# A change to a kernel

A Trainium2 kernel in raw Bass. Each change is traced through the code before it is run; then its result is given, and at the end why.

## The inputs

From the reference program:

~~~python
kernel_name = 'mk_flamingo_gated_d1_seqx_r4_38d104'
~~~

The reference program's inputs, by name, type and shape:

~~~text
x: float32 [32, 128, 512]
ctx_2048: float32 [32, 128, 512]
mask_BxS2_bk0: bool [32, 128]
g_xattn: float32 [1]
g_ffn: float32 [1]
L0_ffn_w_gate: float32 [512, 2048]
L0_ffn_w_up: float32 [512, 2048]
L0_ffn_w_down: float32 [2048, 512]
~~~

## The kernel

This version passes the check below. Parts that the changes do not touch are left out, as marked.

~~~python
from contextlib import ExitStack
import concourse.bass as bass
from concourse import mybir
F32 = mybir.dt.float32
F32R = mybir.dt.float32r
BF16 = mybir.dt.bfloat16
U8 = mybir.dt.uint8
ALU = mybir.AluOpType
ACT = mybir.ActivationFunctionType
AX = mybir.AxisListType
P = 128
B, S, D = 32, 128, 512
M = 128
I = 2048
KC = D // P
GROUP = 4
PASSES = I // (P * GROUP)
IQ = I // PASSES
ROWS = 512
TILES = ROWS // P
BLOCKS = B * S // ROWS
EPS = 1e-5
SCALE = float(D) ** -0.5
BIG = 1e30
RING = 8
LAST_LAG = 7
CONVERT = {1: (0,), 2: (1,), 3: (2, 3)}
VALID = {1: (0,), 2: (1,), 3: (2, 3)}
KEEP = {0: (2, ALU.is_ge, 2.0), 1: (0, ALU.is_ge, 1.0), 2: (1, ALU.is_le, 0.0), 3: (3, ALU.is_le, 1.0)}
PAIR = {(0, 1): 0, (2, 3): 1, (1, 3): 2, (0, 2): 3, (1, 2): 4, (0, 3): 5}
def wait(engine, semaphore, value):
    if not isinstance(value, int) or value > 0:
        engine.wait_ge(semaphore, value)
def wait_apart(engine, semaphore, value, started):
    engine.wait_ge(started, 1)
    wait(engine, semaphore, value)
def flamingo_gated(nc, x, ctx, mask, g_xattn, g_ffn, w_gate, w_up, w_down, out):
    xnT_dram = nc.dram_tensor("xnT_scratch", [BLOCKS, P, KC, ROWS], F32).ap()
    gate_view = w_gate.rearrange("(c p) i -> p c i", p=P)
    up_view = w_up.rearrange("(c p) i -> p c i", p=P)
    down_view = w_down.rearrange("(q p j) n -> q p (j n)", p=P, j=GROUP)
    out_view = out.rearrange("b s d -> s b d")
    whole = ExitStack()
    with whole:
        def sb(name, shape, dtype, scope=whole):
            return scope.enter_context(nc.sbuf_tensor(name, shape, dtype))
        def sem(name, scope=whole):
            return scope.enter_context(nc.semaphore(name))
        rows = sb("rows", [P, B * D], F32)
        gu_hi = sb("gu_hi", [P, 2, GROUP, KC, P], F32R)
        gu_lo = sb("gu_lo", [P, 2, GROUP, KC, P], F32R)
        dn_hi = sb("dn_hi", [P, GROUP, D], F32R)
        dn_lo = sb("dn_lo", [P, GROUP, D], F32R)
        gu_raw = sb("gu_raw", [P, 2, KC, IQ], F32)
        dn_raw = gu_raw[:, 0]
        x_raw = sb("x_raw", [P, KC, ROWS], F32)
        ffn_gate = sb("ffn_gate", [P, 1], F32)
        x_loaded, x_hi_done, x_lo_done = sem("x_loaded"), sem("x_hi_done"), sem("x_lo_done")
        x1nT_free = [sem(f"x1nT_free{t}") for t in range(TILES)]
        gate_raw_loaded, up_raw_loaded, dn_raw_loaded = sem("gate_raw_loaded"), sem("up_raw_loaded"), sem("dn_raw_loaded")
        gu_hi_done, gu_lo_done = sem("gu_hi_done"), sem("gu_lo_done")
        dn_hi_done, dn_lo_done = sem("dn_hi_done"), sem("dn_lo_done")
        def gu_raw_of(g, j):
            return gu_raw[:, g, :, j:IQ:GROUP]
        def split_gu_hi(act, q, j):
            act.wait_ge(gate_raw_loaded, 16 * (q + 1))
            act.wait_ge(up_raw_loaded, 16 * (q + 1))
            for g in range(2):
                nc.scalar.activation(gu_hi[:, g, j], gu_raw_of(g, j), ACT.Copy).then_inc(gu_hi_done, 1)
        def split_gu_lo(engine, instructions, q, j, which=range(2)):
            for g in which:
                engine.wait_ge(gu_hi_done, 2 * GROUP * q + 2 * j + g + 1)
                instructions.tensor_tensor(gu_lo[:, g, j], gu_raw_of(g, j), gu_hi[:, g, j].bitcast(F32),
                                        ALU.subtract).then_inc(gu_lo_done, 1)
        def split_dn_hi(act, q, j):
            act.wait_ge(dn_raw_loaded, 16 * (q + 1))
            nc.scalar.activation(dn_hi[:, j], dn_raw[:, j], ACT.Copy).then_inc(dn_hi_done, 1)
        def split_dn_lo(engine, instructions, q, j):
            engine.wait_ge(dn_hi_done, GROUP * q + j + 1)
            instructions.tensor_tensor(dn_lo[:, j], dn_raw[:, j], dn_hi[:, j].bitcast(F32),
                                    ALU.subtract).then_inc(dn_lo_done, 1)
        def split_first_x_hi(act, c):
            act.wait_ge(x_loaded, 16)
            nc.scalar.activation(dn_hi[:, c], x_raw[:, c], ACT.Copy).then_inc(x_hi_done, 1)
        def split_first_x_lo(dve, c):
            dve.wait_ge(x_hi_done, c + 1)
            nc.vector.tensor_tensor(dn_lo[:, c], x_raw[:, c], dn_hi[:, c].bitcast(F32),
                                    ALU.subtract).then_inc(x_lo_done, 1)
        attention(nc, sb, sem, x=x, ctx=ctx, mask=mask, g_xattn=g_xattn, g_ffn=g_ffn, rows=rows, gu_raw=gu_raw, ffn_gate=ffn_gate,
                  xnT_dram=xnT_dram, x_raw=x_raw, x_loaded=x_loaded, x1nT_free=x1nT_free, gate_view=gate_view,
                  up_view=up_view, gate_raw_loaded=gate_raw_loaded, up_raw_loaded=up_raw_loaded,
                  split_gu_hi=split_gu_hi, split_gu_lo=split_gu_lo, split_first_x_hi=split_first_x_hi,
                  split_first_x_lo=split_first_x_lo)
        feed_forward(nc, sb, sem, rows=rows, ffn_gate=ffn_gate, gu_raw=gu_raw, dn_raw=dn_raw, gu_hi=gu_hi, gu_lo=gu_lo, dn_hi=dn_hi,
                     dn_lo=dn_lo, xnT_dram=xnT_dram, out_view=out_view, x_raw=x_raw, x1nT_free=x1nT_free,
                     gate_view=gate_view, up_view=up_view, down_view=down_view, gate_raw_loaded=gate_raw_loaded,
                     up_raw_loaded=up_raw_loaded, dn_raw_loaded=dn_raw_loaded, gu_lo_done=gu_lo_done,
                     dn_lo_done=dn_lo_done, split_gu_hi=split_gu_hi, split_gu_lo=split_gu_lo, split_dn_hi=split_dn_hi,
                     split_dn_lo=split_dn_lo, split_first_x_lo=split_first_x_lo, x_loaded=x_loaded, x_hi_done=x_hi_done,
                     x_lo_done=x_lo_done)
def attention(nc, sb, sem, *, x, ctx, mask, g_xattn, g_ffn, rows, gu_raw, ffn_gate, xnT_dram, x_raw, x_loaded,
              x1nT_free, gate_view, up_view, gate_raw_loaded, up_raw_loaded, split_gu_hi, split_gu_lo,
              split_first_x_hi, split_first_x_lo):
    scope = ExitStack()
    with scope:
        def sbuf(name, shape, dtype=F32):
            return sb(name, shape, dtype, scope)
        def psum(name, shape):
            return scope.enter_context(nc.psum_tensor(name, shape, F32))
        def semaphore(name):
            return sem(name, scope)
# ... lines 112 to 115 left out
        xnT = sbuf("xnT", [P, 2, KC, P])
# ... lines 117 to 135 left out
        minus_half = sbuf("minus_half", [P, 1])
        xattn_gate = sbuf("xattn_gate", [P, 1])
        gates_in = sbuf("gates_in", [P, 2])
        valid = sbuf("valid", [P, B])
        gate_valid = sbuf("gate_valid", [P, B])
        ident = sbuf("ident", [P, P])
        ps_xT = psum("ps_xT", [P, KC, P])
        ps_cT = psum("ps_cT", [P, KC, P])
        ps_sc = [psum(f"ps_sc{i}", [P, 512]) for i in range(2)]
        ps_pT = psum("ps_pT", [P, 512])
        ps_av = [psum(f"ps_av{i}", [P, D]) for i in range(2)]
        ps_nT = psum("ps_nT", [P, KC, P])
        x_in_loaded = [semaphore(f"x_in_loaded{k}") for k in range(RING)]
        ctx_in_loaded = [semaphore(f"ctx_in_loaded{k}") for k in range(RING)]
        gates_loaded, mask_loaded = semaphore("gates_loaded"), semaphore("mask_loaded")
        neg_mean_done, shift_done = semaphore("neg_mean_done"), semaphore("shift_done")
        ident_set, ident_done, half_done = semaphore("ident_set"), semaphore("ident_done"), semaphore("half_done")
        gates_done, valid_done, gate_valid_done = semaphore("gates_done"), semaphore("valid_done"), semaphore("gate_valid_done")
        bn1_done, stats1_done = semaphore("bn1_done"), semaphore("stats1_done")
        bn2_done, stats2_done = semaphore("bn2_done"), semaphore("stats2_done")
        var_eps_done = [semaphore(f"var_eps{i}_done") for i in (1, 2)]
        rstd_done = [semaphore(f"rstd{i}_done") for i in (1, 2)]
        xn_done, x1n_done = semaphore("xn_done"), semaphore("x1n_done")
        xT_done, cT_done, xT_copied, cT_copied = (semaphore(n) for n in ("xT_done", "cT_done", "xT_copied", "cT_copied"))
        scores_done, neg_scores_done, neg_max_done = (
            semaphore(n) for n in ("scores_done", "neg_scores_done", "neg_max_done"))
        probs_done, pT_done, pT_copied = semaphore("probs_done"), semaphore("pT_done"), semaphore("pT_copied")
        av_done, x1_done = semaphore("av_done"), semaphore("x1_done")
        inv_sum_done, out_scale_done = semaphore("inv_sum_done"), semaphore("out_scale_done")
        nT_done, nT_copied = semaphore("nT_done"), semaphore("nT_copied")
        def slots(engine, slot):
            def at_of(it, k):
                def at(lag):
                    r, kk = it + (k - lag) // RING, (k - lag) % RING
                    if isinstance(r, int) and not 0 <= r < B // RING:
                        return None
                    return r, kk
                return at
            for k in range(RING):
                slot(at_of(0, k), 0, k)
            with engine.Fori(1, B // RING) as it:
                for k in range(RING):
                    slot(at_of(it, k), None, k)
            for k in range(LAST_LAG):
                slot(at_of(B // RING, k), B // RING, k)
        block = scope.enter_context(nc.Block())
        @block.sync
        def _(sp):
            def load(r, k):
                b = RING * r + k
                wait(sp, av_done, b - RING + 1)
                wait(sp, x1_done, b - RING + 1)
                sp.dma_start(x_in[:, k], x[bass.ds(b, 1)].rearrange("b s d -> (b s) d")).then_inc(x_in_loaded[k], 16)
                sp.dma_start(ctx_in[:, k], ctx[bass.ds(b, 1)].rearrange("b s d -> (b s) d")).then_inc(ctx_in_loaded[k], 16)
            def store(r, k):
                b = RING * r + k
                t = k % TILES
                sp.wait_ge(nT_copied, b + 1)
                sp.dma_start(xnT_dram[bass.ds(2 * r + k // TILES, 1), :, :, t * P:(t + 1) * P].rearrange("r p c n -> (r p) c n"),
                             x1nT[:, t]).then_inc(x1nT_free[t], 16)
            for k in range(RING):
                load(0, k)
                if k == 1:
                    sp.dma_start(mask_in, mask.rearrange("b m -> (b m)").rearrange("(a n) -> a n", a=1)
                                 .to_broadcast([P, B * M])).then_inc(mask_loaded, 16)
                    for n, g in enumerate((g_xattn, g_ffn)):
                        sp.dma_start(gates_in[:, n:n + 1], g.rearrange("(a n) -> a n", a=1)
                                     .to_broadcast([P, 1])).then_inc(gates_loaded, 16)
            ahead = 2
            for k in range(ahead):
                load(1, k)
            sp.dma_start(gu_raw[:, 0], gate_view[:, :, 0:IQ]).then_inc(gate_raw_loaded, 16)
            sp.dma_start(gu_raw[:, 1], up_view[:, :, 0:IQ]).then_inc(up_raw_loaded, 16)
            with sp.Fori(1, B // RING - 1) as r:
                for k in range(RING):
                    store(r - 1, k)
                    load(r + (k + ahead) // RING, (k + ahead) % RING)
            for k in range(RING):
                store(B // RING - 2, k)
                if k + ahead < RING:
                    load(B // RING - 1, k + ahead)
            for t in range(TILES):
                sp.wait_ge(x1nT_free[t], 16 * 2)
            sp.dma_start(x_raw[:].rearrange("p c n -> p (c n)"),
                         xnT_dram[0].rearrange("p c n -> p (c n)")).then_inc(x_loaded, 16)
            for k in range(RING):
                store(B // RING - 1, k)
        @block.gpsimd
        def _(pool):
            nc.gpsimd.memset(eps[:], EPS)
            nc.gpsimd.memset(minus_one[:], -1.0)
            nc.gpsimd.memset(minus_half[:], -0.5).then_inc(half_done, 1)
            nc.gpsimd.memset(ident[:], 0.0).then_inc(ident_set, 1)
            pool.wait_ge(ident_set, 1)
            nc.gpsimd.affine_select(out=ident[:], in_=ident[:], compare_op=ALU.not_equal, fill=1.0, base=0,
                                    pattern=[[-1, P]], channel_multiplier=1).then_inc(ident_done, 1)
            pool.wait_ge(half_done, 1)
            def inverse_deviation(which, k, b):
                pool.wait_ge((stats1_done, stats2_done)[which], b + 1)
                nc.gpsimd.tensor_tensor(var_eps[:, which, k:k + 1], bn_mv[:, which, k, 1:2], eps[:],
                                        ALU.add).then_inc(var_eps_done[which], 1)
                if which == 0:
                    nc.gpsimd.tensor_tensor(neg_mean[:, k:k + 1], bn_mv[:, 0, k, 0:1], minus_one[:],
                                            ALU.mult).then_inc(neg_mean_done, 1)
                pool.wait_ge(var_eps_done[which], b + 1)
                nc.gpsimd.tensor_tensor(rstd[:, which, k:k + 1], var_eps[:, which, k:k + 1], minus_half[:],
                                        ALU.pow).then_inc(rstd_done[which], 1)
            def slot(at, it, k0):
                if at(6) is not None:
                    r, k = at(6)
                    inverse_deviation(1, k, RING * r + k)
                if at(0) is not None:
                    r, k = at(0)
                    b = RING * r + k
                    inverse_deviation(0, k, b)
                    pool.wait_ge(neg_mean_done, b + 1)
                    pool.wait_ge(rstd_done[0], b + 1)
                    nc.gpsimd.tensor_tensor(neg_mean_rstd[:, k:k + 1], neg_mean[:, k:k + 1], rstd[:, 0, k:k + 1],
                                            ALU.mult).then_inc(shift_done, 1)
                if at(4) is not None:
                    r, k = at(4)
                    b = RING * r + k
                    pool.wait_ge(probs_done, b + 1)
                    nc.gpsimd.tensor_tensor(inv_sum[:, k:k + 1], prob_sum[:, k:k + 1], minus_one[:],
                                            ALU.pow).then_inc(inv_sum_done, 1)
                    if isinstance(b, int) and b == 0:
                        pool.wait_ge(gate_valid_done, 1)
                    wait_apart(pool, inv_sum_done, b + 1, half_done)
                    nc.gpsimd.tensor_tensor(out_scale[:, k:k + 1], inv_sum[:, k:k + 1], gate_valid[:, bass.ds(b, 1)],
                                            ALU.mult).then_inc(out_scale_done, 1)
                if it == B // RING and k0 == 5:
                    split_gu_lo(pool, nc.gpsimd, 0, 0, [0])
                if it == 0 and k0 in CONVERT:
                    pool.wait_ge(mask_loaded, 16)
                    for at_m in CONVERT[k0]:
                        part = slice(at_m * RING * M, (at_m + 1) * RING * M)
                        nc.gpsimd.tensor_scalar(mask_neg[:, part], mask_in[:, part], -BIG, BIG, ALU.mult,
                                                ALU.add).then_inc(x1nT_free[at_m], 16)
            slots(pool, slot)
        @block.scalar
        def _(act):
            def slot(at, it, k0):
                if at(1) is not None:
                    r, k = at(1)
                    b = RING * r + k
                    wait(act, scores_done, b - 1)
                    act.wait_ge(cT_done, b + 1)
                    nc.scalar.activation(ctxT[:, k % 2], ps_cT[:], ACT.Copy).then_inc(cT_copied, 1)
                    act.wait_ge(xT_done, b + 1)
                    nc.scalar.activation(xnT[:, k % 2], ps_xT[:], ACT.Copy).then_inc(xT_copied, 1)
                if at(3) is not None:
                    r, k = at(3)
                    b = RING * r + k
                    act.wait_ge(neg_max_done, b + 1)
                    wait(act, pT_done, b - 1)
                    nc.scalar.activation(probs[:, k % 2], neg_scores[:, k % 2], ACT.Exp, bias=neg_max[:, k:k + 1],
                                         scale=-1.0, accum_out=prob_sum[:, k:k + 1]).then_inc(probs_done, 1)
                if at(0) is not None:
                    r, k = at(0)
                    b = RING * r + k
                    wait(act, xT_done, b - 1)
                    act.wait_ge(shift_done, b + 1)
                    nc.scalar.activation(xn[:, k % 2], x_in[:, k], ACT.Identity, bias=neg_mean_rstd[:, k:k + 1],
                                         scale=rstd[:, 0, k:k + 1]).then_inc(xn_done, 1)
                if at(7) is not None:
                    r, k = at(7)
                    b = RING * r + k
                    t = k % TILES
                    act.wait_ge(x1nT_free[t], 16 * (2 * r + k // TILES + 1))
                    act.wait_ge(nT_done, b + 1)
                    nc.scalar.activation(x1nT[:, t], ps_nT[:], ACT.Copy).then_inc(nT_copied, 1)
                if at(3) is not None:
                    r, k = at(3)
                    b = RING * r + k
                    act.wait_ge(pT_done, b + 1)
                    wait(act, av_done, b - 1)
                    nc.scalar.activation(probsT[:, k % 2], ps_pT[:, 0:P], ACT.Copy).then_inc(pT_copied, 1)
                if it == 0 and k0 == 1:
                    act.wait_ge(gates_loaded, 32)
                    nc.scalar.activation(xattn_gate[:], gates_in[:, 0:1], ACT.Tanh).then_inc(gates_done, 1)
                    nc.scalar.activation(ffn_gate[:], gates_in[:, 1:2], ACT.Tanh).then_inc(gates_done, 1)
                if it == B // RING and k0 < GROUP:
                    split_gu_hi(act, 0, k0)
                if it == B // RING and 2 <= k0 < 2 + KC:
                    split_first_x_hi(act, k0 - 2)
            slots(act, slot)
        @block.vector
        def _(dve):
            def slot(at, it, k0):
                if at(0) is not None:
                    r, k = at(0)
# ... lines 327 to 343 left out
                if at(3) is not None:
                    r, k = at(3)
                    b = RING * r + k
                    wait(dve, probs_done, b - 1)
                    dve.wait_ge(scores_done, b + 1)
                    if isinstance(b, int) and b == 0:
# ... lines 350 to 364 left out
                    nc.vector.scalar_tensor_tensor(rows[:, bass.ds(b * D, D)], ps_av[k % 2][:], out_scale[:, k:k + 1],
                                                   x_in[:, k], ALU.mult, ALU.add).then_inc(x1_done, 1)
                if at(6) is not None:
                    r, k = at(6)
                    b = RING * r + k
                    wait(dve, nT_done, b - 1)
                    dve.wait_ge(rstd_done[1], b + 1)
                    nc.vector.tensor_scalar(x1n[:, k % 2], rows[:, bass.ds(b * D, D)], bn_mv[:, 1, k, 0:1],
                                            rstd[:, 1, k:k + 1], ALU.subtract, ALU.mult).then_inc(x1n_done, 1)
                if at(5) is not None:
                    r, k = at(5)
                    b = RING * r + k
                    wait_apart(dve, x1_done, b + 1, bn1_done)
                    nc.vector.bn_stats(bn6[:, 1, k % 2], rows[:, bass.ds(b * D, D)]).then_inc(bn2_done, 1)
                if it == 0 and k0 == 3:
                    dve.wait_ge(valid_done, TILES)
                    dve.wait_ge(gates_done, 1)
                    nc.vector.tensor_scalar(gate_valid[:], valid[:], xattn_gate[:], None, ALU.mult).then_inc(gate_valid_done, 1)
            slots(dve, slot)
            for c in range(KC // 2):
                split_first_x_lo(dve, c)
        @block.tensor
        def _(pe):
            pe.wait_ge(ident_done, 1)
            def slot(at, it, k0):
                if at(1) is not None:
                    r, k = at(1)
                    b = RING * r + k
                    pe.wait_ge(ctx_in_loaded[k], 16 * (r + 1))
                    wait(pe, cT_copied, b)
                    for c in range(KC):
                        last = nc.tensor.transpose(ps_cT[:, c], ctx_in[:, k, c * P:(c + 1) * P], ident[:])
                    last.then_inc(cT_done, 1)
                    pe.wait_ge(xn_done, b + 1)
                    wait(pe, xT_copied, b)
                    for c in range(KC):
                        last = nc.tensor.transpose(ps_xT[:, c], xn[:, k % 2, c * P:(c + 1) * P], ident[:])
                    last.then_inc(xT_done, 1)
                if at(2) is not None:
                    r, k = at(2)
                    b = RING * r + k
                    pe.wait_ge(xT_copied, b + 1)
                    pe.wait_ge(cT_copied, b + 1)
                    wait(pe, neg_scores_done, b - 1)
                    for c in range(KC):
                        last = nc.tensor.matmul(ps_sc[k % 2][:, 0:M], xnT[:, k % 2, c], ctxT[:, k % 2, c],
                                                start=(c == 0), stop=(c == KC - 1))
                    last.then_inc(scores_done, 1)
                if at(7) is not None:
                    r, k = at(7)
                    b = RING * r + k
                    pe.wait_ge(x1n_done, b + 1)
                    wait(pe, nT_copied, b)
                    for c in range(KC):
                        last = nc.tensor.transpose(ps_nT[:, c], x1n[:, k % 2, c * P:(c + 1) * P], ident[:])
                    last.then_inc(nT_done, 1)
                if at(4) is not None:
                    r, k = at(4)
                    b = RING * r + k
                    pe.wait_ge(pT_copied, b + 1)
                    wait(pe, x1_done, b - 1)
                    nc.tensor.matmul(ps_av[k % 2][:], probsT[:, k % 2], ctx_in[:, k], start=True,
                                     stop=True).then_inc(av_done, 1)
                if at(3) is not None:
                    r, k = at(3)
                    b = RING * r + k
                    pe.wait_ge(probs_done, b + 1)
                    wait(pe, pT_copied, b)
                    nc.tensor.transpose(ps_pT[:, 0:P], probs[:, k % 2], ident[:]).then_inc(pT_done, 1)
            slots(pe, slot)
def feed_forward(nc, sb, sem, *, rows, ffn_gate, gu_raw, dn_raw, gu_hi, gu_lo, dn_hi, dn_lo, xnT_dram, out_view, x_raw,
                 x1nT_free, gate_view, up_view, down_view, gate_raw_loaded, up_raw_loaded, dn_raw_loaded,
                 gu_lo_done, dn_lo_done, split_gu_hi, split_gu_lo, split_dn_hi, split_dn_lo,
                 split_first_x_lo, x_loaded, x_hi_done, x_lo_done):
    STEPS = PASSES * BLOCKS
    scope = ExitStack()
    with scope:
        def sbuf(name, shape, dtype=F32):
            return sb(name, shape, dtype, scope)
        def psum(name, shape):
            return scope.enter_context(nc.psum_tensor(name, shape, F32))
        def semaphore(name):
            return sem(name, scope)
        h_lo = sbuf("h_lo", [P, GROUP, ROWS], F32R)
        x_hi = sbuf("x_hi", [P, KC, ROWS], F32R)
        x_lo = sbuf("x_lo", [P, KC, ROWS], F32R)
        silu = sbuf("silu", [P, 2, ROWS])
        hidden = sbuf("hidden", [P, GROUP, ROWS])
        hidden_abs = sbuf("hidden_abs", [P, GROUP, ROWS])
        beats = sbuf("beats", [P, 6, ROWS], BF16)
        part = sbuf("part", [P, 4, ROWS], BF16)
        wins = sbuf("wins", [P, 4, ROWS], BF16)
        h_hi = sbuf("h_hi", [P, GROUP, ROWS], F32R)
        ps_gate = [psum(f"ps_gate{i}", [P, ROWS]) for i in range(2)]
        ps_up = [psum(f"ps_up{i}", [P, ROWS]) for i in range(2)]
        ps_y = [psum(f"ps_y{i}", [P, D]) for i in range(TILES)]
        gate_done, up_done, silu_done = semaphore("gate_done"), semaphore("up_done"), semaphore("silu_done")
        hidden_done, abs_done, beats_done = semaphore("hidden_done"), semaphore("abs_done"), semaphore("beats_done")
        part_done, wins_done, kept_done = semaphore("part_done"), semaphore("wins_done"), semaphore("kept_done")
        h_hi_done, h_lo_done = semaphore("h_hi_done"), semaphore("h_lo_done")
        y_done, y_added, stored = semaphore("y_done"), semaphore("y_added"), semaphore("stored")
        def steps(engine, step):
            step(0, 0, 0, first=True)
            with engine.Fori(0, PASSES - 1) as q:
                with engine.Fori(1, BLOCKS - 1) as r:
                    step(q * BLOCKS + r, q, r)
                step(q * BLOCKS + BLOCKS - 1, q, BLOCKS - 1, last=True)
                step(q * BLOCKS + BLOCKS, q + 1, 0, first=True)
            q = PASSES - 1
            with engine.Fori(1, BLOCKS - 1) as r:
                step(q * BLOCKS + r, q, r)
            step(q * BLOCKS + BLOCKS - 1, q, BLOCKS - 1)
        block = scope.enter_context(nc.Block())
        @block.sync
        def _(sp):
            def load_x(s, r):
                wait(sp, x_hi_done, KC * s)
                wait(sp, x_lo_done, KC * s)
                sp.dma_start(x_raw[:].rearrange("p c n -> p (c n)"),
                             xnT_dram[bass.ds(r, 1)].rearrange("r p c n -> (r p) (c n)")).then_inc(x_loaded, 16)
            def load_gu_raw(q):
                sp.wait_ge(dn_lo_done, GROUP * q)
                sp.dma_start(gu_raw[:, 0], gate_view[:, :, bass.ds(q * IQ, IQ)]).then_inc(gate_raw_loaded, 16)
                sp.dma_start(gu_raw[:, 1], up_view[:, :, bass.ds(q * IQ, IQ)]).then_inc(up_raw_loaded, 16)
            def store_block(s, r):
                sp.wait_ge(y_added, TILES * (s + 1))
                sp.dma_start(out_view[:, bass.ds(r * TILES, TILES), :],
                             rows[:, bass.ds(r * TILES * D, TILES * D)].rearrange("p (b d) -> p b d", d=D)
                             ).then_inc(stored, 16)
            for t in range(TILES):
                sp.wait_ge(x1nT_free[t], 16 * (1 + BLOCKS))
            sp.wait_ge(gu_lo_done, 2 * GROUP)
            sp.dma_start(dn_raw.rearrange("p c n -> p (c n)"), down_view[0]).then_inc(dn_raw_loaded, 16)
            with sp.Fori(0, PASSES - 1) as q:
                load_x(q * BLOCKS + 1, 1)
                load_gu_raw(q + 1)
                with sp.Fori(2, BLOCKS) as r:
                    load_x(q * BLOCKS + r, r)
                load_x(q * BLOCKS + BLOCKS, 0)
                sp.wait_ge(gu_lo_done, 2 * GROUP * (q + 2))
                sp.dma_start(dn_raw.rearrange("p c n -> p (c n)"),
                             down_view[bass.ds(q + 1, 1)].rearrange("q p n -> (q p) n")).then_inc(dn_raw_loaded, 16)
            base = (PASSES - 1) * BLOCKS
            load_x(base + 1, 1)
            with sp.Fori(2, BLOCKS) as r:
                load_x(base + r, r)
                store_block(base + r - 2, r - 2)
            store_block(STEPS - 2, BLOCKS - 2)
            for t in range(TILES):
                sp.wait_ge(y_added, TILES * (STEPS - 1) + t + 1)
                at = (BLOCKS - 1) * TILES + t
                sp.dma_start(out_view[:, at], rows[:, at * D:(at + 1) * D]).then_inc(stored, 16)
            sp.wait_ge(stored, 16 * (BLOCKS - 1 + TILES))
        def split_x_hi(act, s):
            act.wait_ge(x_loaded, 16 * (s + 1))
            if not isinstance(s, int) or s > 1:
                wait(act, up_done, GROUP * s)
            for c in range(KC):
                nc.scalar.activation(x_hi[:, c], x_raw[:, c], ACT.Copy).then_inc(x_hi_done, 1)
        def split_x_lo(dve, s):
            for c in range(KC):
                dve.wait_ge(x_hi_done, KC * s + c + 1)
                nc.vector.tensor_tensor(x_lo[:, c], x_raw[:, c], x_hi[:, c].bitcast(F32),
                                        ALU.subtract).then_inc(x_lo_done, 1)
        @block.gpsimd
        def _(pool):
            split_gu_lo(pool, nc.gpsimd, 0, 0, [1])
            for j in range(1, GROUP):
                split_gu_lo(pool, nc.gpsimd, 0, j)
            for j in range(GROUP):
                split_dn_lo(pool, nc.gpsimd, 0, j)
        @block.scalar
        def _(act):
            def step(s, q, r, first=False, last=False):
                very_first, very_last = (isinstance(s, int) and s == n for n in (0, STEPS - 1))
                for j in range(GROUP):
                    n = GROUP * s + j
                    act.wait_ge(gate_done, n + 1)
                    wait(act, hidden_done, n - 1)
                    nc.scalar.activation(silu[:, j % 2], ps_gate[j % 2][:], ACT.Silu).then_inc(silu_done, 1)
                    act.wait_ge(hidden_done, n + 1)
                    nc.scalar.activation(hidden_abs[:, j], hidden[:, j], ACT.Abs).then_inc(abs_done, 1)
                    if last:
                        split_gu_hi(act, q + 1, j)
                    if very_first and j == 1:
                        split_x_hi(act, 1)
                if very_last:
                    wait(act, up_done, GROUP * STEPS)
                elif not very_first:
                    split_x_hi(act, s + 1)
                    wait(act, y_done, TILES * s)
                for j in range(GROUP):
                    act.wait_ge(kept_done, GROUP * s + j + 1)
                    nc.scalar.activation((x_hi if very_last else h_hi)[:, j], hidden[:, j],
                                         ACT.Copy).then_inc(h_hi_done, 1)
                if first:
                    if very_first:
                        act.wait_ge(up_done, GROUP)
                    for j in range(GROUP):
                        split_dn_hi(act, q, j)
            steps(act, step)
        @block.vector
        def _(dve):
            def compare(s, i, j):
                dve.wait_ge(abs_done, GROUP * s + j + 1)
                return nc.vector.tensor_tensor(beats[:, PAIR[i, j]], hidden_abs[:, i], hidden_abs[:, j], ALU.is_ge)
            def add_y(s, r, tiles=range(TILES)):
                for t in tiles:
                    dve.wait_ge(y_done, TILES * s + t + 1)
                    row = rows[:, bass.ds((TILES * r + t) * D, D)]
                    nc.vector.scalar_tensor_tensor(row, ps_y[t][:], ffn_gate[:], row, ALU.mult,
                                                   ALU.add).then_inc(y_added, 1)
            def step(s, q, r, first=False, last=False):
                very_first, very_last = (isinstance(s, int) and s == n for n in (0, STEPS - 1))
                for j in range(GROUP):
                    n = GROUP * s + j
                    wait(dve, h_lo_done, n - GROUP + 1)
                    dve.wait_ge(silu_done, n + 1)
                    dve.wait_ge(up_done, n + 1)
                    nc.vector.tensor_tensor(hidden[:, j], ps_up[j % 2][:], silu[:, j % 2], ALU.mult).then_inc(hidden_done, 1)
                    for i in range(j - 1):
                        compare(s, i, j - 1)
                    if last:
                        split_gu_lo(dve, nc.vector, q + 1, j)
                    if very_first and j == 1:
                        split_x_lo(dve, 1)
                if not very_first and not very_last:
                    split_x_lo(dve, s + 1)
                for i in range(GROUP - 1):
                    compared = compare(s, i, GROUP - 1)
                compared.then_inc(beats_done, 1)
                dve.wait_ge(beats_done, s + 1)
                nc.vector.tensor_tensor(part[:, 0:2], beats[:, 2:4], beats[:, 0:2], ALU.subtract)
                nc.vector.tensor_tensor(part[:, 2], beats[:, PAIR[0, 1]], beats[:, PAIR[0, 2]], ALU.add)
                nc.vector.tensor_tensor(part[:, 3], beats[:, PAIR[1, 3]], beats[:, PAIR[2, 3]], ALU.add).then_inc(part_done, 1)
                dve.wait_ge(part_done, s + 1)
                nc.vector.tensor_tensor(wins[:, 0:2], part[:, 0:2],
                                        beats[:, PAIR[1, 2]:PAIR[1, 2] + 1].to_broadcast([P, 2, ROWS]), ALU.add)
                nc.vector.tensor_tensor(wins[:, 2:4], part[:, 2:4],
                                        beats[:, PAIR[0, 3]:PAIR[0, 3] + 1].to_broadcast([P, 2, ROWS]),
                                        ALU.add).then_inc(wins_done, 1)
                dve.wait_ge(wins_done, s + 1)
                for j in range(GROUP):
                    at, test, bound = KEEP[j]
                    nc.vector.scalar_tensor_tensor(hidden[:, j], wins[:, at], bound, hidden[:, j], test,
                                                   ALU.mult).then_inc(kept_done, 1)
                def take_lower_parts(hi, lo):
                    for j in range(GROUP):
                        dve.wait_ge(h_hi_done, GROUP * s + j + 1)
                        nc.vector.tensor_tensor(lo[:, j], hidden[:, j], hi[:, j].bitcast(F32),
                                                ALU.subtract).then_inc(h_lo_done, 1)
                if very_last:
                    add_y(s - 1, r - 1, [0])
                    take_lower_parts(x_hi, x_lo)
                    add_y(s - 1, r - 1, range(1, TILES))
                else:
                    if not very_first:
                        add_y(s - 1, BLOCKS - 1 if first else r - 1)
                    take_lower_parts(h_hi, h_lo)
                if first and not very_first:
                    for j in range(GROUP):
                        split_dn_lo(dve, nc.vector, q, j)
            for c in range(KC // 2, KC):
                split_first_x_lo(dve, c)
            steps(dve, step)
            add_y(STEPS - 1, BLOCKS - 1)
        @block.tensor
        def _(pe):
            def three_products(bank, a_hi, a_lo, b_hi, b_lo, start, stop):
                nc.tensor.matmul(bank, a_hi, b_hi, start=start, stop=False)
                nc.tensor.matmul(bank, a_hi, b_lo, start=False, stop=False)
                return nc.tensor.matmul(bank, a_lo, b_hi, start=False, stop=stop)
            def gate_up(s, q=None, b_hi=x_hi, b_lo=x_lo):
                for j in range(GROUP):
                    n = GROUP * s + j
                    if q is not None:
                        pe.wait_ge(gu_lo_done, 2 * GROUP * q + 2 * j + 1)
                    wait(pe, silu_done, n - 1)
                    for c in range(KC):
                        if j == 0:
                            pe.wait_ge(x_lo_done, KC * s + c + 1)
                        last = three_products(ps_gate[j % 2][:], gu_hi[:, 0, j, c], gu_lo[:, 0, j, c],
                                              b_hi[:, c], b_lo[:, c], c == 0, c == KC - 1)
                    last.then_inc(gate_done, 1)
                    if q is not None:
                        pe.wait_ge(gu_lo_done, 2 * GROUP * q + 2 * j + 2)
                    wait(pe, hidden_done, n - 1)
                    for c in range(KC):
                        last = three_products(ps_up[j % 2][:], gu_hi[:, 1, j, c], gu_lo[:, 1, j, c],
                                              b_hi[:, c], b_lo[:, c], c == 0, c == KC - 1)
                    last.then_inc(up_done, 1)
            def down(s, q=None, hi=h_hi, lo=h_lo):
                if q is not None:
                    pe.wait_ge(dn_lo_done, GROUP * (q + 1))
                for t in range(TILES):
                    if hi is x_hi:
                        pe.wait_ge(y_added, TILES * (s - 1) + t + 1)
                    for j in range(GROUP):
                        if t == 0:
                            pe.wait_ge(h_lo_done, GROUP * s + j + 1)
                        at = slice(t * P, (t + 1) * P)
                        last = three_products(ps_y[t][:], hi[:, j, at], lo[:, j, at], dn_hi[:, j], dn_lo[:, j],
                                              j == 0, j == GROUP - 1)
                    last.then_inc(y_done, 1)
            def step(s, q, r, first=False, last=False):
                if isinstance(s, int) and s == 0:
                    gate_up(0, 0, dn_hi, dn_lo)
                    return
                gate_up(s, q if first else None)
                if not first:
                    down(s - 1, q if not isinstance(r, int) or r == 1 else None)
                else:
                    down(s - 1)
            steps(pe, step)
            down(STEPS - 1, hi=x_hi, lo=x_lo)
INS = ["x", "ctx_2048", "mask_BxS2_bk0", "g_xattn", "g_ffn", "L0_ffn_w_gate", "L0_ffn_w_up", "L0_ffn_w_down"]
def kernel(**inputs):
# ... lines 682 to 686 left out
    for name in INS:
        a = np.ascontiguousarray(inputs[name])
        arrays[f"in_{name}"] = a
        args.append(nc.dram_tensor(f"in_{name}", a.shape, mybir.dt.from_np(a.dtype), kind="ExternalInput").ap())
    args.append(nc.dram_tensor("out_rows", (B, S, D), F32, kind="ExternalOutput").ap())
# ... lines 692 to 695 left out
~~~

## The check

Each version is built for the chip and then run in the instruction-level simulator with its race detector on. The run must end, and the outputs must be finite and agree with the reference within bounds. A version can fail by a data race, a semaphore race, a deadlock, NaN or inf, wrong values, a read of memory that it has not written, or a refusal by the build. The simulator fills memory that was never written with NaN and refuses most reads of bytes that still belong to an earlier tile. The race detector takes semaphore waits and drains, with what follows from them, as order. Queue order serves between TensorE's matmuls and transposes, except in the row-tile case below; on another engine it does not order a compute instruction's write after an earlier compute instruction's read, whatever the distance. It also counts as data races, when nothing orders them, two engines on one PSUM bank and 32-partition quadrant, reads included; two matmuls from different row tiles of one tiling mode into one bank and quadrant; and two Pool instructions in which different Q7 cores both read or both write the same 16 partitions, the cores being counted from each operand's start partition. A wait on an engine's compute instruction covers its earlier compute instructions. Most reads of SBUF or PSUM bytes last written under another tensor's name are refused, padding included.

## Change 1, to the kernel above

~~~diff
--- before.py
+++ after.py
@@ -26,6 +26,8 @@
 LAST_LAG = 7
 CONVERT = {1: (0,), 2: (1,), 3: (2, 3)}
 VALID = {1: (0,), 2: (1,), 3: (2, 3)}
+FIRST_X = {2: (0,), 3: (1,), 4: (2,), 5: (3,)}
+FIRST_GU = {0: (0,), 1: (1,), 2: (2,), 3: (3,)}
 KEEP = {0: (2, ALU.is_ge, 2.0), 1: (0, ALU.is_ge, 1.0), 2: (1, ALU.is_le, 0.0), 3: (3, ALU.is_le, 1.0)}
 PAIR = {(0, 1): 0, (2, 3): 1, (1, 3): 2, (0, 2): 3, (1, 2): 4, (0, 3): 5}
 def wait(engine, semaphore, value):
@@ -34,6 +36,10 @@
 def wait_apart(engine, semaphore, value, started):
     engine.wait_ge(started, 1)
     wait(engine, semaphore, value)
+def three_products(nc, bank, a_hi, a_lo, b_hi, b_lo, start, stop):
+    nc.tensor.matmul(bank, a_hi, b_hi, start=start, stop=False)
+    nc.tensor.matmul(bank, a_hi, b_lo, start=False, stop=False)
+    return nc.tensor.matmul(bank, a_lo, b_hi, start=False, stop=stop)
 def flamingo_gated(nc, x, ctx, mask, g_xattn, g_ffn, w_gate, w_up, w_down, out):
     xnT_dram = nc.dram_tensor("xnT_scratch", [BLOCKS, P, KC, ROWS], F32).ap()
     gate_view = w_gate.rearrange("(c p) i -> p c i", p=P)
@@ -55,11 +61,13 @@
         dn_raw = gu_raw[:, 0]
         x_raw = sb("x_raw", [P, KC, ROWS], F32)
         ffn_gate = sb("ffn_gate", [P, 1], F32)
+        ps_gate0 = whole.enter_context(nc.psum_tensor("ps_gate0", [P, ROWS], F32))
         x_loaded, x_hi_done, x_lo_done = sem("x_loaded"), sem("x_hi_done"), sem("x_lo_done")
         x1nT_free = [sem(f"x1nT_free{t}") for t in range(TILES)]
         gate_raw_loaded, up_raw_loaded, dn_raw_loaded = sem("gate_raw_loaded"), sem("up_raw_loaded"), sem("dn_raw_loaded")
         gu_hi_done, gu_lo_done = sem("gu_hi_done"), sem("gu_lo_done")
         dn_hi_done, dn_lo_done = sem("dn_hi_done"), sem("dn_lo_done")
+        gate_done = sem("gate_done")
         def gu_raw_of(g, j):
             return gu_raw[:, g, :, j:IQ:GROUP]
         def split_gu_hi(act, q, j):
@@ -86,21 +94,28 @@
             dve.wait_ge(x_hi_done, c + 1)
             nc.vector.tensor_tensor(dn_lo[:, c], x_raw[:, c], dn_hi[:, c].bitcast(F32),
                                     ALU.subtract).then_inc(x_lo_done, 1)
+        def first_gate(pe, chunks):
+            for c in chunks:
+                pe.wait_ge(x_lo_done, c + 1)
+                last = three_products(nc, ps_gate0[:], gu_hi[:, 0, 0, c], gu_lo[:, 0, 0, c], dn_hi[:, c], dn_lo[:, c],
+                                      c == 0, c == KC - 1)
+            if c == KC - 1:
+                last.then_inc(gate_done, 1)
         attention(nc, sb, sem, x=x, ctx=ctx, mask=mask, g_xattn=g_xattn, g_ffn=g_ffn, rows=rows, gu_raw=gu_raw, ffn_gate=ffn_gate,
                   xnT_dram=xnT_dram, x_raw=x_raw, x_loaded=x_loaded, x1nT_free=x1nT_free, gate_view=gate_view,
                   up_view=up_view, gate_raw_loaded=gate_raw_loaded, up_raw_loaded=up_raw_loaded,
                   split_gu_hi=split_gu_hi, split_gu_lo=split_gu_lo, split_first_x_hi=split_first_x_hi,
-                  split_first_x_lo=split_first_x_lo)
+                  split_first_x_lo=split_first_x_lo, first_gate=first_gate, gu_lo_done=gu_lo_done, ps_gate0=ps_gate0)
         feed_forward(nc, sb, sem, rows=rows, ffn_gate=ffn_gate, gu_raw=gu_raw, dn_raw=dn_raw, gu_hi=gu_hi, gu_lo=gu_lo, dn_hi=dn_hi,
                      dn_lo=dn_lo, xnT_dram=xnT_dram, out_view=out_view, x_raw=x_raw, x1nT_free=x1nT_free,
                      gate_view=gate_view, up_view=up_view, down_view=down_view, gate_raw_loaded=gate_raw_loaded,
                      up_raw_loaded=up_raw_loaded, dn_raw_loaded=dn_raw_loaded, gu_lo_done=gu_lo_done,
                      dn_lo_done=dn_lo_done, split_gu_hi=split_gu_hi, split_gu_lo=split_gu_lo, split_dn_hi=split_dn_hi,
-                     split_dn_lo=split_dn_lo, split_first_x_lo=split_first_x_lo, x_loaded=x_loaded, x_hi_done=x_hi_done,
-                     x_lo_done=x_lo_done)
+                     split_dn_lo=split_dn_lo, x_loaded=x_loaded, x_hi_done=x_hi_done,
+                     x_lo_done=x_lo_done, ps_gate0=ps_gate0, gate_done=gate_done)
 def attention(nc, sb, sem, *, x, ctx, mask, g_xattn, g_ffn, rows, gu_raw, ffn_gate, xnT_dram, x_raw, x_loaded,
               x1nT_free, gate_view, up_view, gate_raw_loaded, up_raw_loaded, split_gu_hi, split_gu_lo,
-              split_first_x_hi, split_first_x_lo):
+              split_first_x_hi, split_first_x_lo, first_gate, gu_lo_done, ps_gate0):
     scope = ExitStack()
     with scope:
         def sbuf(name, shape, dtype=F32):
@@ -139,7 +154,7 @@
         valid = sbuf("valid", [P, B])
         gate_valid = sbuf("gate_valid", [P, B])
         ident = sbuf("ident", [P, P])
-        ps_xT = psum("ps_xT", [P, KC, P])
+        ps_xT = ps_gate0[:].rearrange("p (c n) -> p c n", c=KC)
         ps_cT = psum("ps_cT", [P, KC, P])
         ps_sc = [psum(f"ps_sc{i}", [P, 512]) for i in range(2)]
         ps_pT = psum("ps_pT", [P, 512])
@@ -263,8 +278,8 @@
                     wait_apart(pool, inv_sum_done, b + 1, half_done)
                     nc.gpsimd.tensor_tensor(out_scale[:, k:k + 1], inv_sum[:, k:k + 1], gate_valid[:, bass.ds(b, 1)],
                                             ALU.mult).then_inc(out_scale_done, 1)
-                if it == B // RING and k0 == 5:
-                    split_gu_lo(pool, nc.gpsimd, 0, 0, [0])
+                if it == B // RING and k0 in (1, 5):
+                    split_gu_lo(pool, nc.gpsimd, 0, 0, [0 if k0 == 1 else 1])
                 if it == 0 and k0 in CONVERT:
                     pool.wait_ge(mask_loaded, 16)
                     for at_m in CONVERT[k0]:
@@ -282,7 +297,7 @@
                     act.wait_ge(cT_done, b + 1)
                     nc.scalar.activation(ctxT[:, k % 2], ps_cT[:], ACT.Copy).then_inc(cT_copied, 1)
                     act.wait_ge(xT_done, b + 1)
-                    nc.scalar.activation(xnT[:, k % 2], ps_xT[:], ACT.Copy).then_inc(xT_copied, 1)
+                    nc.scalar.activation(xnT[:, k % 2], ps_xT, ACT.Copy).then_inc(xT_copied, 1)
                 if at(3) is not None:
                     r, k = at(3)
                     b = RING * r + k
@@ -314,10 +329,11 @@
                     act.wait_ge(gates_loaded, 32)
                     nc.scalar.activation(xattn_gate[:], gates_in[:, 0:1], ACT.Tanh).then_inc(gates_done, 1)
                     nc.scalar.activation(ffn_gate[:], gates_in[:, 1:2], ACT.Tanh).then_inc(gates_done, 1)
-                if it == B // RING and k0 < GROUP:
-                    split_gu_hi(act, 0, k0)
-                if it == B // RING and 2 <= k0 < 2 + KC:
-                    split_first_x_hi(act, k0 - 2)
+                if it == B // RING:
+                    for c in FIRST_X.get(k0, ()):
+                        split_first_x_hi(act, c)
+                    for j in FIRST_GU.get(k0, ()):
+                        split_gu_hi(act, 0, j)
             slots(act, slot)
         @block.vector
         def _(dve):
@@ -368,6 +384,8 @@
                     r, k = at(6)
                     b = RING * r + k
                     wait(dve, nT_done, b - 1)
+                    if it == B // RING and k0 == 5:
+                        split_first_x_lo(dve, 0)
                     dve.wait_ge(rstd_done[1], b + 1)
                     nc.vector.tensor_scalar(x1n[:, k % 2], rows[:, bass.ds(b * D, D)], bn_mv[:, 1, k, 0:1],
                                             rstd[:, 1, k:k + 1], ALU.subtract, ALU.mult).then_inc(x1n_done, 1)
@@ -381,7 +399,7 @@
                     dve.wait_ge(gates_done, 1)
                     nc.vector.tensor_scalar(gate_valid[:], valid[:], xattn_gate[:], None, ALU.mult).then_inc(gate_valid_done, 1)
             slots(dve, slot)
-            for c in range(KC // 2):
+            for c in range(1, KC):
                 split_first_x_lo(dve, c)
         @block.tensor
         def _(pe):
@@ -418,6 +436,10 @@
                     for c in range(KC):
                         last = nc.tensor.transpose(ps_nT[:, c], x1n[:, k % 2, c * P:(c + 1) * P], ident[:])
                     last.then_inc(nT_done, 1)
+                if it == B // RING and k0 == 5:
+                    pe.wait_ge(xT_copied, B)
+                    pe.wait_ge(gu_lo_done, 1)
+                    first_gate(pe, [0])
                 if at(4) is not None:
                     r, k = at(4)
                     b = RING * r + k
@@ -432,10 +454,11 @@
                     wait(pe, pT_copied, b)
                     nc.tensor.transpose(ps_pT[:, 0:P], probs[:, k % 2], ident[:]).then_inc(pT_done, 1)
             slots(pe, slot)
+            first_gate(pe, range(1, KC))
 def feed_forward(nc, sb, sem, *, rows, ffn_gate, gu_raw, dn_raw, gu_hi, gu_lo, dn_hi, dn_lo, xnT_dram, out_view, x_raw,
                  x1nT_free, gate_view, up_view, down_view, gate_raw_loaded, up_raw_loaded, dn_raw_loaded,
                  gu_lo_done, dn_lo_done, split_gu_hi, split_gu_lo, split_dn_hi, split_dn_lo,
-                 split_first_x_lo, x_loaded, x_hi_done, x_lo_done):
+                 x_loaded, x_hi_done, x_lo_done, ps_gate0, gate_done):
     STEPS = PASSES * BLOCKS
     scope = ExitStack()
     with scope:
@@ -455,10 +478,10 @@
         part = sbuf("part", [P, 4, ROWS], BF16)
         wins = sbuf("wins", [P, 4, ROWS], BF16)
         h_hi = sbuf("h_hi", [P, GROUP, ROWS], F32R)
-        ps_gate = [psum(f"ps_gate{i}", [P, ROWS]) for i in range(2)]
+        ps_gate = [ps_gate0, psum("ps_gate1", [P, ROWS])]
         ps_up = [psum(f"ps_up{i}", [P, ROWS]) for i in range(2)]
         ps_y = [psum(f"ps_y{i}", [P, D]) for i in range(TILES)]
-        gate_done, up_done, silu_done = semaphore("gate_done"), semaphore("up_done"), semaphore("silu_done")
+        up_done, silu_done = semaphore("up_done"), semaphore("silu_done")
         hidden_done, abs_done, beats_done = semaphore("hidden_done"), semaphore("abs_done"), semaphore("beats_done")
         part_done, wins_done, kept_done = semaphore("part_done"), semaphore("wins_done"), semaphore("kept_done")
         h_hi_done, h_lo_done = semaphore("h_hi_done"), semaphore("h_lo_done")
@@ -528,7 +551,6 @@
                                         ALU.subtract).then_inc(x_lo_done, 1)
         @block.gpsimd
         def _(pool):
-            split_gu_lo(pool, nc.gpsimd, 0, 0, [1])
             for j in range(1, GROUP):
                 split_gu_lo(pool, nc.gpsimd, 0, j)
             for j in range(GROUP):
@@ -624,35 +646,34 @@
                 if first and not very_first:
                     for j in range(GROUP):
                         split_dn_lo(dve, nc.vector, q, j)
-            for c in range(KC // 2, KC):
-                split_first_x_lo(dve, c)
             steps(dve, step)
             add_y(STEPS - 1, BLOCKS - 1)
         @block.tensor
         def _(pe):
-            def three_products(bank, a_hi, a_lo, b_hi, b_lo, start, stop):
-                nc.tensor.matmul(bank, a_hi, b_hi, start=start, stop=False)
-                nc.tensor.matmul(bank, a_hi, b_lo, start=False, stop=False)
-                return nc.tensor.matmul(bank, a_lo, b_hi, start=False, stop=stop)
-            def gate_up(s, q=None, b_hi=x_hi, b_lo=x_lo):
+            def up(s, j, q, b_hi, b_lo):
+                if q is not None:
+                    pe.wait_ge(gu_lo_done, 2 * GROUP * q + 2 * j + 2)
+                wait(pe, hidden_done, GROUP * s + j - 1)
+                for c in range(KC):
+                    last = three_products(nc, ps_up[j % 2][:], gu_hi[:, 1, j, c], gu_lo[:, 1, j, c],
+                                          b_hi[:, c], b_lo[:, c], c == 0, c == KC - 1)
+                last.then_inc(up_done, 1)
+            def gate_up(s, q=None, b_hi=x_hi, b_lo=x_lo, gate_begun=False):
                 for j in range(GROUP):
                     n = GROUP * s + j
+                    if j == 0 and gate_begun:
+                        up(s, j, q, b_hi, b_lo)
+                        continue
                     if q is not None:
                         pe.wait_ge(gu_lo_done, 2 * GROUP * q + 2 * j + 1)
                     wait(pe, silu_done, n - 1)
                     for c in range(KC):
                         if j == 0:
                             pe.wait_ge(x_lo_done, KC * s + c + 1)
-                        last = three_products(ps_gate[j % 2][:], gu_hi[:, 0, j, c], gu_lo[:, 0, j, c],
+                        last = three_products(nc, ps_gate[j % 2][:], gu_hi[:, 0, j, c], gu_lo[:, 0, j, c],
                                               b_hi[:, c], b_lo[:, c], c == 0, c == KC - 1)
                     last.then_inc(gate_done, 1)
-                    if q is not None:
-                        pe.wait_ge(gu_lo_done, 2 * GROUP * q + 2 * j + 2)
-                    wait(pe, hidden_done, n - 1)
-                    for c in range(KC):
-                        last = three_products(ps_up[j % 2][:], gu_hi[:, 1, j, c], gu_lo[:, 1, j, c],
-                                              b_hi[:, c], b_lo[:, c], c == 0, c == KC - 1)
-                    last.then_inc(up_done, 1)
+                    up(s, j, q, b_hi, b_lo)
             def down(s, q=None, hi=h_hi, lo=h_lo):
                 if q is not None:
                     pe.wait_ge(dn_lo_done, GROUP * (q + 1))
@@ -663,12 +684,12 @@
                         if t == 0:
                             pe.wait_ge(h_lo_done, GROUP * s + j + 1)
                         at = slice(t * P, (t + 1) * P)
-                        last = three_products(ps_y[t][:], hi[:, j, at], lo[:, j, at], dn_hi[:, j], dn_lo[:, j],
+                        last = three_products(nc, ps_y[t][:], hi[:, j, at], lo[:, j, at], dn_hi[:, j], dn_lo[:, j],
                                               j == 0, j == GROUP - 1)
                     last.then_inc(y_done, 1)
             def step(s, q, r, first=False, last=False):
                 if isinstance(s, int) and s == 0:
-                    gate_up(0, 0, dn_hi, dn_lo)
+                    gate_up(0, 0, dn_hi, dn_lo, gate_begun=True)
                     return
                 gate_up(s, q if first else None)
                 if not first:
~~~

### Trace

1. Hunks in order.
- `FIRST_X`, `FIRST_GU`: tables for the Act tail slots.
- `three_products` becomes a module function taking `nc`.
- `ps_gate0` (one bank) and `gate_done` are allocated in `whole`.
- `first_gate` is new: PE, reading gu_hi/gu_lo[:,0,0], dn_hi and dn_lo, writing ps_gate0, waiting on x_lo_done.
- Call and signature changes pass `first_gate`, `gu_lo_done`, `ps_gate0` and `gate_done`; `split_first_x_lo` leaves feed_forward.
- `ps_xT` becomes a view of ps_gate0.
- Pool: gu_lo j=0, g=0 at k0=1 and g=1 at k0=5; its feed-forward line goes.
- Act: reads `ps_xT` directly; within a slot x_hi precedes gu_hi.
- DVE: x_lo chunk 0 at k0=5, chunks 1 to 3 after the slots; the feed-forward loop goes.
- PE: gate chunk 0 at k0=5, chunks 1 to 3 after the slots.
- Feed-forward: ps_gate list, `up` helper, `gate_begun`.

2. PSUM space and names. Attention holds ps_gate0, ps_cT, two ps_sc, ps_pT, two ps_av and ps_nT: 8 banks of 2 KiB. Feed-forward holds ps_gate0, ps_gate1, two ps_up and four ps_y: 8. The total is exactly the 8 banks that the Trainium skill's PSUM page gives. The view `ps_gate0[:].rearrange("p (c n) -> p c n", c=KC)` splits 512 into 4 x 128 with no change of bytes; `ps_xT[:, c]` is [128,128], and Act's [128,4,128] input matches `xnT[:, k % 2]`. Transposes and products are both written under the tensor ps_gate0, so no name changes hands.

3. Python names. `first_gate` closes over gu_hi, gu_lo, dn_hi, dn_lo, x_lo_done and gate_done, all made in `whole` before the call. `last` and `c` are set by the loop. With [0] the test `c == KC - 1` is false and nothing is incremented; with range(1, 4) it ends at c = 3 and gate_done gets 1. Calls and signatures agree on the added and removed arguments. All uses of three_products now carry `nc`. One semaphore merely moves scope.

4. Do the guards fire once? `slots` passes `it` as 0, None in the Fori body, and 4 in the tail, k = 0..6. B // RING = 4, so all new code is in the tail. At k0=5, at(6) gives r = 4 + (-1)//8 = 3, kk = 7, b = 31: not None, so the nested DVE line is emitted. The PE line is at slot level, also once.

5. Is gate chunk 0 written over an unread transpose? The last ps_xT write is b=31, at(1) of tail slot k0=0. Act copies it and brings xT_copied to 32. PE has `pe.wait_ge(xT_copied, B)` with B = 32 before the first product. Thus every Act read of the bank is complete, and no later slot touches ps_xT (at(1) is None from k0=1). The bank has no second engine in it until silu, which waits gate_done 1. That closes both the write-after-read hazard and the bank conflict.

6. Operands of chunk 0. `pe.wait_ge(gu_lo_done, 1)`: Pool's only earlier increment is g=0, j=0, which itself waited gu_hi_done 1, so gu_hi[:,0,0] and gu_lo[:,0,0] are both written. `pe.wait_ge(x_lo_done, 1)`: DVE wrote dn_lo chunk 0 after x_hi_done 1, covering dn_hi chunk 0, and Act had waited x_loaded 16. Chunks 1 to 3 wait x_lo_done 2, 3, 4. The shapes are the ones the removed path used: stationary [128,128], moving [128,512], fp32r, one bank. Act is meanwhile writing other chunks of dn_hi: disjoint bytes.

7. Is the accumulation split by other PE work? After chunk 0 comes slot k0=6, whose at(7) is b=31: transposes into ps_nT. By the PSUM page of the Trainium skill, a start clears bits only in the bank it writes, and ps_nT is another bank. Chunk 0's first product has start=True, wiping the bits the transposes left; the remaining eleven accumulate. The final one has stop=True. The sum survives.

8. Deadlock, Pool at k0=1. It waits gu_hi_done 1, given by Act at the end of tail slot k0=0. Call that slot 32. Act there needs neg_max for b=29, nT_done for b=25 and pT_done for b=29. nT for b=25 needs x1n, hence rstd[1] for b=25, made by Pool in slot 31. PE's slot 32 at(4), b=28, needs x1_done 27, whose out_scale b=26 is Pool slot 30. All Pool work involved precedes slot 33. The raw gate and up loads were issued early by SP. Some DVE lines of slot are left out; the visible dependencies form no cycle.

9. Deadlock, DVE at k0=5. It waits x_hi_done 1, from Act slot 34 (`FIRST_X` key 2). Act there waits x_loaded, which SP issues after store b=23, needing nT_copied 24: Act slot 30. The loads SP does on the way need only av_done and x1_done of older batches. DVE then proceeds to x1n b=31. PE slot 37 comes to the gate after at(7) b=30, needing x1n_done 31 from DVE slot 36 and nT_copied 30 from Act slot 36. Act slot 36 also does x_hi chunk 2, already loaded. Then PE slot 38 needs x1n_done 32, after DVE's chunk 0, which depends on nothing of PE beyond nT_done 30 (PE slot 36). No loop closes.

10. Could swapping x_hi before gu_hi in slots 2 and 3 block? x_loaded comes independently of gu_hi 2 and 3, as shown in step 9. Pool's k0=5 wait is gu_hi_done 2, from slot 32.

11. Semaphore counts. x_lo_done: 1 at k0=5, then 2, 3, 4 by the same engine. gu_lo_done: 1, 2 in attention, then j=1..3 to 8 in feed-forward; SP's `sp.wait_ge(gu_lo_done, 2 * GROUP)` still matches. gate_done: 1 from first_gate, then j=1..3 give 2, 3, 4; Act waits n + 1. Each has one incrementing engine in this stretch.

12. Step 0 of feed-forward. With gate_begun, j=0 runs `up` alone: gu_lo_done 2, and no x_lo_done wait. Is dn_lo covered there? PE already waited x_lo_done 4 in first_gate. The hidden_done value is -1, so none is emitted. j=1 waits gu_lo_done 3 and 4; j=2 waits silu_done 1 before rewriting ps_gate0. Later steps call `up` with the same values as before, GROUP*s + j - 1.

13. Overwrites afterwards. Act's split_dn_hi waits up_done 4, which covers all earlier PE reads of dn_hi and dn_lo, first_gate included, and through PE the DVE reads of dn_hi. Pool's split_dn_lo follows dn_hi_done. SP's load_x(1) waits x_hi_done 4 and x_lo_done 4 before rewriting x_raw. Pool's g=0 and g=1 pieces both start at partition 0, so its cores do not cross.

14. Weighing. No fault emerged on the printed lines. The riskiest access is the PE write of gate chunk 0 into the bank that held ps_xT while attention still runs; `pe.wait_ge(xT_copied, B)` closes it, with the separate ps_nT bank protecting the open sum. The forecast is that the version passes, with the omitted vector lines as the residual doubt.

Verdict before the run: it passes the check (chance of passing: 91 in 100).

### Result

The version passed the check.

## Why change 1 passed

A near version read memory that it had not written, or went out of bounds:

~~~text
RuntimeError: Attempt to read data for sbuf tensor dn_lo (id: 10) accessed memory that's uninitialized
~~~

From that version to this one:

~~~diff
--- before.py
+++ after.py
@@ -385,5 +385,5 @@
                     b = RING * r + k
                     wait(dve, nT_done, b - 1)
-                    if it == B // RING and k0 == 6:
+                    if it == B // RING and k0 == 5:
                         split_first_x_lo(dve, 0)
                     dve.wait_ge(rstd_done[1], b + 1)
@@ -437,5 +437,5 @@
                         last = nc.tensor.transpose(ps_nT[:, c], x1n[:, k % 2, c * P:(c + 1) * P], ident[:])
                     last.then_inc(nT_done, 1)
-                if it == B // RING and k0 == 6:
+                if it == B // RING and k0 == 5:
                     pe.wait_ge(xT_copied, B)
                     pe.wait_ge(gu_lo_done, 1)
~~~

The riskiest place is chunk 0 of the first gate product. PE runs it at `k0 == 5`, and its only cover for `dn_lo[:, 0]` is `pe.wait_ge(x_lo_done, c + 1)`, a count that does not say which chunk was split. The split is nested under `if at(6) is not None`.

At tail slot `it` = 4, k0 = 5, `at(6)` gives r = 4 + (5-6)//8 = 3 and kk = 7, so b = 31 and `split_first_x_lo(dve, 0)` is emitted. It makes the first x_lo_done increment, and `for c in range(1, KC)` makes the other three.

The near version tested `k0 == 6` there. Then r = 4 + 0//8 = 4, which `0 <= r < B // RING` rejects, so `at(6)` is None and the split is never emitted. DVE's chunk 1 makes the count 1, and PE's chunk 0 passes its wait. The message names dn_lo as uninitialized; the read is likely `dn_lo[:, 0]`.

The deciding rule comes from the code (the bound in `at`) and from the simulator's written-memory check. The bank itself is kept right by `pe.wait_ge(xT_copied, B)` with B = 32, and the open sum by ps_nT being another bank, since a start clears bits only in its own bank (PSUM page).

On a chip. No chip run of this version is shown, and a pass in the simulator leaves that open.

The trace in hindsight. The forecast was right. Step 4 decided it: it worked out that at k0 = 5 `at(6)` gives b = 31, "not None, so the nested DVE line is emitted", the very test that fails at k0 = 6. Step 6 tied x_lo_done 1 to DVE's chunk 0, and step 11 counted 1, then 2, 3, 4. Recounted, these hold: 8 banks, eleven accumulating products after the start, gate_done 1 then 2 to 4. Step 8 noted that some DVE lines are left out; the run's end settles the deadlock doubts of steps 8 to 10 for the simulator.

To carry over. When work is hung inside a pipeline slot's lag guard such as `if at(6) is not None`, evaluate the guard at the exact tail slot chosen. A counting semaphore then lets the next chunk's increment stand in for a split that was never emitted.
